# A change to a kernel

A Trainium2 kernel in raw Bass. Each change is traced through the code before it is run; then its result is given, and at the end why.

## The inputs

The reference program's inputs, by name, type and shape:

~~~text
x: float32 [4, 256, 256]
ctx_512: float32 [4, 256, 64]
L0_attn_q_kernel: float32 [256, 2048]
L0_attn_k_kernel: float32 [256, 512]
L0_attn_v_kernel: float32 [256, 512]
L0_attn_out_kernel: float32 [2048, 256]
L0_xattn_W_k: float32 [64, 64]
L0_xattn_b_k: float32 [64]
L0_xattn_ln_gamma: float32 [256]
L0_xattn_ln_beta: float32 [256]
L0_ffn_gate_w: float32 [256, 64]
L0_ffn_bias: float32 [64]
L0_ffn_w_gate: float32 [64, 256, 96]
L0_ffn_w_up: float32 [64, 256, 96]
L0_ffn_w_down: float32 [64, 96, 256]
L0_ffn_ws_gate: float32 [256, 96]
L0_ffn_ws_up: float32 [256, 96]
L0_ffn_ws_down: float32 [96, 256]
L1_attn_Wq: float32 [256, 1536]
L1_attn_Wk: float32 [256, 1536]
L1_attn_Wv: float32 [256, 384]
L1_attn_Wb: float32 [256, 12]
L1_attn_Wa: float32 [256, 12]
L1_attn_Wg: float32 [256, 384]
L1_attn_Wo: float32 [384, 256]
L1_attn_conv_wq: float32 [1536, 4]
L1_attn_conv_wk: float32 [1536, 4]
L1_attn_conv_wv: float32 [384, 4]
L1_attn_A_log: float32 [12]
L1_attn_dt_bias: float32 [12]
L1_attn_norm_w: float32 [32]
L1_xattn_Wq: float32 [2048, 256]
L1_xattn_w_kc_q: float32 [16, 128, 192]
L1_xattn_w_kc_kv: float32 [16, 128, 64]
L1_xattn_W_qr: float32 [16, 192, 64]
L1_xattn_W_kr: float32 [16, 64, 64]
L1_xattn_Wo: float32 [256, 2048]
L1_ffn_sim_matrix: float32 [256, 16]
L1_ffn_gates: float32 [16]
L1_ffn_q_proj: float32 [16, 256, 128]
L1_ffn_k_proj: float32 [16, 256, 128]
L1_ffn_v_proj: float32 [16, 256, 128]
L1_ffn_o_proj: float32 [16, 128, 256]
~~~

## The kernel

This version passes the check below. Parts that the changes do not touch are left out, as marked.

~~~python
from contextlib import ExitStack
import numpy as np
import concourse.bass as bass
from concourse import mybir
F32 = mybir.dt.float32
I32 = mybir.dt.int32
U32 = mybir.dt.uint32
ALU = mybir.AluOpType
ACT = mybir.ActivationFunctionType
AX = mybir.AxisListType.X
ds = bass.ds
P = 128
BATCH, SEQ, DIM, CTX = 4, 256, 256, 64
TOKENS = BATCH * SEQ
TILES = TOKENS // P
KC = DIM // P
LN_EPS = 1e-5
A_HEADS, A_KV, A_HD, A_WINDOW, A_CAP = 16, 4, 128, 128, 50.0
A_G = A_HEADS // A_KV
M_E, M_K, M_F, M_GROUPS, M_KG, M_SCALE = 64, 6, 96, 8, 4, 2.5
M_CAP = 2 * (2 * 128 * M_K // M_E)
D_H, D_K, D_V, D_CONV = 12, 128, 32, 4
X_H, X_K, X_CQ, X_R = 16, 128, 192, 64
X_HALF = X_CQ // 2
F_E, F_H = 16, 128
# ... lines 26 to 64 left out
class Env:
    def __init__(self, nc, ctx, at):
        self.nc, self.at = nc, at
        self.x = ctx.enter_context(nc.sbuf_tensor("x", [P, TILES, DIM], F32))
        self.xT = ctx.enter_context(nc.sbuf_tensor("xT", [P, KC, TOKENS], F32))
        self.const = ctx.enter_context(nc.sbuf_tensor("const", [P, sum(n for _, n in at.values())], F32))
    def c(self, name):
        off, n = self.at[name]
        return self.const[:, off:off + n]
# ... lines 74 to 79 left out
def tools(nc, ctx, tag):
# ... lines 81 to 85 left out
    def sb(name, shape, dt=F32):
        return ctx.enter_context(nc.sbuf_tensor(f"{tag}_{name}", shape, dt))
    def ps(name, shape, dt=F32):
        return ctx.enter_context(nc.psum_tensor(f"{tag}_{name}", shape, dt))
    def sem(name):
        own.append(nc.alloc_semaphore(f"{tag}_{name}"))
        return own[-1]
    return sb, ps, sem
def load_inputs(nc, env, x_in, const_in):
    with ExitStack() as ctx:
        sb, ps, sem = tools(nc, ctx, "load")
        loaded, turned, copied = sem("loaded"), sem("turned"), sem("copied")
        tp = ps("tp", [P, 4, 512])
        with nc.Block() as block:
            @block.sync
            def _(sp):
                sp.dma_start(env.x[:], x_in.rearrange("b (u p) c -> p (b u) c", p=P)).then_inc(loaded, 16)
                sp.dma_start(env.const[:], const_in).then_inc(loaded, 16)
                sp.wait_ge(loaded, 32)
            @block.tensor
            def _(pe):
                pe.wait_ge(loaded, 32)
                turn_x(pe, env, tp, turned, None)
            @block.vector
            def _(dve):
                for n in range(4):
                    dve.wait_ge(turned, n + 1)
                    dve.tensor_copy(env.xT[:, n // 2, 512 * (n % 2):512 * (n % 2) + 512], tp[:, n, :]).then_inc(copied, 1)
def turn_x(pe, env, tp, turned, tile_ready):
    for kc in range(KC):
        for th in range(2):
            for j in range(4):
                t = 4 * th + j
                if tile_ready is not None and kc == 0:
# ... lines 120 to 126 stand in the diff
        stats, mv = sb("stats", [P, TILES, 6]), sb("mv", [P, TILES, 2])
        var, rstd, half = sb("var", [P, TILES]), sb("rstd", [P, TILES]), sb("half", [P, TILES])
        tp = ps("tp", [P, 4, 512])
        stats_ready, mv_ready, var_ready, half_ready = sem("stats_ready"), sem("mv_ready"), sem("var_ready"), sem("half_ready")
        rstd_ready, tile_ready, turned, copied, stored = sem("rstd_ready"), sem("tile_ready"), sem("turned"), sem("copied"), sem("stored")
        with nc.Block() as block:
            @block.vector
            def _(dve):
                for c in range(2):
                    for t in range(H * c, H * c + H):
                        dve.bn_stats(stats[:, t, :], env.x[:, t, :]).then_inc(stats_ready, 1)
                    for t in range(H * c, H * c + H):
                        dve.wait_ge(stats_ready, t + 1)
                        dve.bn_aggr(mv[:, t, :], stats[:, t, :]).then_inc(mv_ready, 1)
                    dve.wait_ge(mv_ready, H * c + H)
                    dve.tensor_scalar(var[:, H * c:H * c + H], mv[:, H * c:H * c + H, 1], LN_EPS, None, ALU.add).then_inc(var_ready, 1)
                for t in range(TILES):
                    if t % H == 0:
                        dve.wait_ge(rstd_ready, t // H + 1)
                    dve.tensor_scalar(env.x[:, t, :], env.x[:, t, :], mv[:, t, 0:1], rstd[:, t:t + 1],
                                      ALU.subtract, ALU.mult).then_inc(tile_ready, 1)
                if out is None:
                    for n in range(0, 4, 2):
                        dve.wait_ge(turned, n + 1)
                        dve.tensor_copy(env.xT[:, n // 2, 0:512], tp[:, n, :]).then_inc(copied, 1)
            @block.gpsimd
            def _(pool):
                pool.memset(half[:], -0.5).then_inc(half_ready, 1)
                pool.wait_ge(half_ready, 1)
# ... lines 156 to 168 stand in the diff
                    turn_x(pe, env, tp, turned, tile_ready)
                @block.scalar
                def _(act):
                    for n in range(1, 4, 2):
                        act.wait_ge(turned, n + 1)
                        act.copy(env.xT[:, n // 2, 512:1024], tp[:, n, :]).then_inc(copied, 1)
            else:
                @block.sync
                def _(sp):
                    view = out.rearrange("b (u p) c -> p (b u) c", p=P)
                    for n in range(2):
                        sp.wait_ge(tile_ready, 4 * n + 4)
                        sp.dma_start(view[:, 4 * n:4 * n + 4, :], env.x[:, 4 * n:4 * n + 4, :]).then_inc(stored, 16)
                    sp.wait_ge(stored, 32)
def window_attention(nc, env, wq, wk, wv, wo):
    SCALE = float(A_HD) ** -0.5
# ... lines 185 to 189 left out
    with ExitStack() as ctx:
        sb, ps, sem = tools(nc, ctx, "wa")
# ... lines 192 to 197 left out
        rec, enc, encT = sb("rec", [P, 2, 2]), sb("enc", [P, 4, 2, A_HD]), sb("encT", [P, A_G, TOKENS])
        pj, lg, pv, po = ps("pj", [P, 2, 512]), ps("lg", [P, 2, 512]), ps("pv", [P, 2, 512]), ps("po", [P, 2, 512])
        w_loaded, wo_loaded = sem("w_loaded"), sem("wo_loaded")
        projected, logits_done, weighted_done, out_done = sem("projected"), sem("logits_done"), sem("weighted_done"), sem("out_done")
        cos_done, sin_done, v_copied, rec_done, normed, added = sem("cos_done"), sem("sin_done"), sem("v_copied"), sem("rec_done"), sem("normed"), sem("added")
        turned, enc_copied = sem("turned"), sem("enc_copied")
        rotated, mask_done, capped_done, exp_done = sem("rotated"), sem("mask_done"), sem("capped_done"), sem("exp_done")
        with nc.Block() as block:
            @block.sync
            def _(sp):
                with sp.Fori(0, A_KV) as g:
                    sp.wait_ge(projected, done(g, PJ, 0))
                    sp.dma_start(wqs[:], wq.rearrange("(k p) n -> p k n", p=P)[:, :, ds(g * (A_G * A_HD), A_G * A_HD)]).then_inc(w_loaded, 16)
                    sp.dma_start(wks[:], wk.rearrange("(k p) n -> p k n", p=P)[:, :, ds(g * A_HD, A_HD)]).then_inc(w_loaded, 16)
                    sp.dma_start(wvs[:], wv.rearrange("(k p) n -> p k n", p=P)[:, :, ds(g * A_HD, A_HD)]).then_inc(w_loaded, 16)
                    sp.wait_ge(out_done, done(g, TILES, 0))
                    sp.dma_start(wos[:], wo.rearrange("(g i p) n -> p g i n", p=P, i=A_G)[:, ds(g, 1), :, :].rearrange("p g i n -> p (g i) n")).then_inc(wo_loaded, 16)
            @block.tensor
            def _(pe):
                credit(pe, projected, logits_done, weighted_done, out_done, turned)
                with pe.Fori(0, A_KV) as g:
# ... lines 219 to 254 left out
                    def turn(j):
                        pe.wait_ge(normed, done(g, UN, 2 * j + 2))
                        if j == 0:
                            pe.wait_ge(added, done(g, TILES, 0))
                        else:
                            pe.wait_ge(enc_copied, done(g, UN // 2, j - 1))
                        for n in range(4):
                            mm = pe.transpose(po[:, j % 2, P * n:P * n + P], enc[:, (2 * j + n // 2) % 4, n % 2, :], env.c("ident"))
                        mm.then_inc(turned, 1)
# ... lines 264 to 278 left out
            def _(dve):
                credit(dve, cos_done, sin_done, v_copied, rec_done, normed, added)
                dve.memset(v[:, :, A_HD:A_HD + 1], 1.0)
                with dve.Fori(0, A_KV) as g:
# ... lines 283 to 292 left out
                    for u in range(UN):
                        tiles = pv[:, u % 2, :].rearrange("p (n c) -> p n c", n=2)
                        dve.wait_ge(weighted_done, done(g, UN, u + 1))
                        dve.reciprocal(rec[:, u % 2, :].rearrange("p (n o) -> p n o", o=1), tiles[:, :, A_HD:A_HD + 1]).then_inc(rec_done, 1)
                        dve.wait_ge(rec_done, done(g, UN, u + 1))
                        dve.wait_ge(turned, done(g, UN // 2, u // 2 - 1))
                        dve.tensor_tensor(enc[:, u % 4, :, :], tiles[:, :, 0:A_HD], rec[:, u % 2, :].rearrange("p (n o) -> p n o", o=1).to_broadcast([P, 2, A_HD]), ALU.mult).then_inc(normed, 1)
                    for t in range(TILES):
                        dve.wait_ge(out_done, done(g, TILES, t + 1))
                        dve.tensor_tensor(env.x[:, t, :], env.x[:, t, :], po[:, t % 2, 0:DIM], ALU.add).then_inc(added, 1)
            @block.gpsimd
            def _(pool):
                credit(pool, rotated, mask_done)
                with pool.Fori(0, A_KV) as g:
# ... lines 307 to 311 left out
                    for u in range(UN):
                        pool.wait_ge(exp_done, done(g, UN, u + 1))
# ... lines 314 to 316 left out
            def _(act):
                credit(act, capped_done, exp_done, enc_copied)
                def cap_and_exp(g, u):
                    act.wait_ge(logits_done, done(g, UN, u + 1))
                    act.activation(capped[:, u % 2, :], lg[:, u % 2, 0:384], ACT.Tanh, scale=SCALE / A_CAP).then_inc(capped_done, 1)
                    act.wait_ge(capped_done, done(g, UN, u + 1))
                    act.wait_ge(mask_done, done(g, UN, u - 1))
                    act.activation(probs[:, u % 2, :], capped[:, u % 2, :], ACT.Exp, scale=A_CAP).then_inc(exp_done, 1)
                def copy_turned(g, j):
                    b, i = divmod(2 * j, A_G)
                    act.wait_ge(turned, done(g, UN // 2, j + 1))
                    act.wait_ge(out_done, done(g, TILES, 0))
                    act.copy(encT[:, i:i + 2, SEQ * b:SEQ * b + SEQ], po[:, j % 2, :].rearrange("p (i t) -> p i t", i=2)).then_inc(enc_copied, 1)
                with act.Fori(0, A_KV) as g:
                    for u in range(UN + 3):
                        if u < UN:
# ... lines 333 to 443 stand in the diff
M_PAD, M_PAIR = 64, 64 + M_CAP
M_RANKS = 8
M_PLACES = TOKENS * M_RANKS
M_GOT = 5
M_LEAD = 12
class Experts:
    def __init__(self, nc, ctx, a, x_rows, placed):
        sb, _, sem = tools(nc, ctx, "mw")
        self.a, self.x_rows, self.placed = a, x_rows, placed
        self.w_gu = sb("gu", [P, M_RING, M_Q, 2, KC * M_F])
        self.w_d = sb("d", [M_F, M_RING, M_Q, DIM])
        self.rows = sb("rows", [P, M_PAIRS, DIM])
        self.wr, self.bias = sb("wr", [P, KC, M_E]), sb("bias", [P, M_E])
        self.wsg, self.wsu, self.wsd = sb("wsg", [P, KC, M_F]), sb("wsu", [P, KC, M_F]), sb("wsd", [M_F, DIM])
        self.router_loaded, self.shared_loaded, self.cleared, self.filled, self.kept = (
            sem(n) for n in ("router_loaded", "shared_loaded", "cleared", "filled", "kept"))
        self.gu_loaded, self.d_loaded = ([sem(f"{n}{s}") for s in range(M_RING)] for n in ("gu_loaded", "d_loaded"))
    def load_gate_up(self, sp, g):
        s = g % M_RING
        for j, name in enumerate(("L0_ffn_w_gate", "L0_ffn_w_up")):
            src = self.a[name].rearrange("e (p k) f -> p e (k f)", k=KC)
            sp.dma_start(self.w_gu[:, s, :, j, :], src[:, M_Q * g:M_Q * g + M_Q, :]).then_inc(self.gu_loaded[s], 16)
    def load_down(self, sp, g):
        s = g % M_RING
        src = self.a["L0_ffn_w_down"].rearrange("e f c -> f e c")
        sp.dma_start(self.w_d[:, s, :, :], src[:, M_Q * g:M_Q * g + M_Q, :]).then_inc(self.d_loaded[s], 16)
    def clear_source(self, pool):
        pool.memset(self.rows[:, 0:M_K, :], 0.0).then_inc(self.cleared, 1)
    def prefetch(self, sp):
        a = self.a
        sp.dma_start(self.wr[:], a["L0_ffn_gate_w"].rearrange("(k p) n -> p k n", p=P)).then_inc(self.router_loaded, 16)
        sp.dma_start(self.bias[:], a["L0_ffn_bias"].rearrange("(o d) -> o d", o=1).to_broadcast([P, M_E])).then_inc(self.router_loaded, 16)
# ... lines 476 to 484 left out
def routed_experts(nc, env, ew):
    G, GE, NG = M_GROUPS, M_E // M_GROUPS, M_GROUPS4
    A, B = slice(0, M_CAP), slice(M_PAD, M_PAIR)
    with ExitStack() as ctx:
        sb, ps, sem = tools(nc, ctx, "me")
# ... lines 490 to 507 left out
        op, hp, tp, ht = ps("op", [P, 2, 512]), ps("hp", [P, 2, 512]), ps("tp", [P, 2, 512]), ps("ht", [P, 2, 512])
# ... lines 509 to 513 left out
        x_turned, xs_copied, hidden, silu_done, prod_done, prod_turned, prod_copied, down_done, o_copied = (
# ... lines 515 to 518 left out
        with nc.Block() as block:
# ... lines 520 to 533 left out
            def _(pe):
# ... lines 535 to 552 left out
                def turn(g):
# ... lines 554 to 608 left out
                for n in range(4):
                    bank = (tp, ht)[n // 2]
# ... lines 611 to 614 left out
            def _(act):
# ... lines 616 to 623 left out
                def gate(g):
# ... lines 625 to 627 left out
                    view = hp[0:M_PAIR, g % 2, 0:4 * M_F].rearrange("p (j u f) -> p j u f", u=2, f=M_F)
# ... lines 629 to 638 left out
            def _(dve):
# ... lines 640 to 700 left out
                first, second = env.c("upto")[0:2 * M_CAP, M_CAP - 1:M_CAP], env.c("after")[0:2 * M_CAP, M_CAP - 1:M_CAP]
# ... lines 702 to 718 left out
                def product(g):
# ... lines 720 to 722 left out
                    view = hp[0:M_PAIR, g % 2, 0:4 * M_F].rearrange("p (j u f) -> p j u f", u=2, f=M_F)
# ... lines 724 to 780 left out
D_N = D_H * D_V
# ... lines 782 to 784 left out
        sb, ps, sem = tools(nc, ctx, "dp")
# ... lines 786 to 791 left out
        z, u, s, s2, poly, up2, sp_ = (sb(n, [P, TILES, D_H]) for n in ("z", "u", "s", "s2", "poly", "up2", "sp"))
        pj, tp, dec, ab = ps("pj", [P, 2, 512]), ps("tp", [P, 2, 512]), ps("dec", [P, 2, TILES * D_H]), ps("ab", [P, TILES, 2 * D_H])
        loaded, projected, raw_copied, conv_done, silu_done, turned, v_copied = (sem(n) for n in ("loaded", "projected", "raw_copied", "conv_done", "silu_done", "turned", "v_copied"))
# ... lines 795 to 799 left out
            def _(sp):
                sp.dma_start(wv[:], a["L1_attn_Wv"].rearrange("(k p) n -> p k n", p=P)).then_inc(loaded, 16)
                sp.dma_start(wab[:, :, 0:D_H], a["L1_attn_Wb"].rearrange("(k p) n -> p k n", p=P)).then_inc(loaded, 16)
                sp.dma_start(wab[:, :, D_H:2 * D_H], a["L1_attn_Wa"].rearrange("(k p) n -> p k n", p=P)).then_inc(loaded, 16)
                sp.dma_start(cw[:], a["L1_attn_conv_wv"].rearrange("(m p) k -> p m k", p=P)).then_inc(loaded, 16)
                sp.dma_start(dt_b[:], a["L1_attn_dt_bias"].rearrange("(o d) -> o d", o=1).to_broadcast([P, D_H])).then_inc(loaded, 16)
                sp.dma_start(a_log[:], a["L1_attn_A_log"].rearrange("(o d) -> o d", o=1).to_broadcast([P, D_H])).then_inc(loaded, 16)
# ... lines 807 to 890 left out
    EPS = 1e-6
# ... lines 892 to 894 left out
        sb, ps, sem = tools(nc, ctx, "dh")
# ... lines 896 to 902 left out
        nrm, gq, power = sb("nrm", [P, D_H, 2, N8]), sb("gq", [P, D_H, BATCH]), sb("power", [P, 2, N8])
# ... lines 904 to 915 left out
        pj, tp, lv, bd = ps("pj", [P, 2, 512]), ps("tp", [P, 2, 512]), ps("lv", [P, 2, 512]), ps("bd", [P, 2, 512])
# ... lines 917 to 920 left out
        turned, k0_copied, squared, summed, smalls, pow_done, gq_done = (
            sem(n) for n in ("turned", "k0_copied", "squared", "summed", "smalls", "pow_done", "gq_done"))
        gm_done, seg_done, exp_done, em_done, eb_done = (sem(n) for n in ("gm_done", "seg_done", "exp_done", "em_done", "eb_done"))
# ... lines 924 to 929 left out
        r_done, sol_done, dl0_done, de_done, s_done, o_done, s_copied, ks_done = (
            sem(n) for n in ("r_done", "sol_done", "dl0_done", "de_done", "s_done", "o_done", "s_copied", "ks_done"))
# ... lines 932 to 1428 left out
                    pool.tensor_tensor(E[a % 2][c][:], all4("after"), spread(by_cb(a, G_)[:, c, :], P), ALU.mult).then_inc(gm_done, 1)
# ... lines 1430 to 1461 left out
        sb, ps, sem = tools(nc, ctx, "df")
        wo_s, wg_s, nw = sb("wo", [P, 3, DIM]), sb("wg", [P, KC, D_N]), sb("nw", [P, 1])
        sq, ms, msc, rstd = sb("sq", [P, TILES, D_N]), sb("ms", [P, TILES * D_H]), sb("msc", [P, TILES * D_H]), sb("rstd", [P, TILES * D_H])
        gate, og, oT = sb("gate", [P, TILES, D_N]), sb("og", [P, TILES, D_N]), sb("oT", [P, 2, 3, P])
        tp, po, gp = ps("tp", [P, 2, 512]), ps("po", [P, 2, 512]), ps("gp", [P, 2, 512])
        loaded, g_loaded, weighted, squared, summed, scaled, inverted, rstd_done, normed, gate_done, gate_silu, gated, turned, copied, out_done, added = (
            sem(n) for n in ("loaded", "g_loaded", "weighted", "squared", "summed", "scaled", "inverted", "rstd_done", "normed", "gate_done", "gate_silu", "gated", "turned", "copied", "out_done", "added"))
# ... lines 1469 to 1471 left out
            def _(sp):
                sp.dma_start(wg_s[:], wg.rearrange("(k p) n -> p k n", p=P)).then_inc(g_loaded, 16)
                for q in range(P // D_V):
                    sp.dma_start(nw[D_V * q:D_V * q + D_V, :], norm_w.rearrange("(d o) -> d o", o=1)).then_inc(loaded, 16)
                sp.dma_start(wo_s[:], wo.rearrange("(m p) n -> p m n", p=P)).then_inc(loaded, 16)
# ... lines 1477 to 1509 left out
            def _(pool):
                for t in range(TILES):
                    pool.wait_ge(gate_silu, t + 1)
                    pool.wait_ge(normed, t + 1)
                    pool.tensor_tensor(og[:, t, :].rearrange("p (h d) -> p h d", d=D_V), o[:, :, t, :], gate[:, t, :].rearrange("p (h d) -> p h d", d=D_V), ALU.mult).then_inc(gated, 1)
# ... lines 1515 to 1546 left out
def latent_attention(nc, env, ctxT, wq, wkcq, wqrP, wkrT, wkv, woT):
    NH = 2
# ... lines 1549 to 1552 left out
        sb, ps, sem = tools(nc, ctx, "la")
        kraw, kprod, kcos = sb("kraw", [CTX, TOKENS]), sb("kprod", [CTX, BATCH, SEQ]), sb("kcos", [CTX, BATCH, SEQ])
        kvT, kvt = sb("kvT", [P, TOKENS]), sb("kvt", [P, TILES, CTX])
# ... lines 1556 to 1560 left out
        nmax, total, rec = sb("nmax", [P, NH, TILES]), sb("total", [P, NH, TILES]), sb("rec", [P, NH, TILES])
# ... lines 1562 to 1564 left out
        loaded, k_done, k_rot, kt_done, kt_copied, padded = (sem(n) for n in ("loaded", "k_done", "k_rot", "kt_done", "kt_copied", "padded"))
        w_loaded, absorbed, mo_done, qb_done, qc_done, sc_done, tr_done, cx_done, po_done = (
            sem(n) for n in ("w_loaded", "absorbed", "mo_done", "qb_done", "qc_done", "sc_done", "tr_done", "cx_done", "po_done"))
        absorbed_copied, qc_copied, exp_done, eT_copied = (sem(n) for n in ("absorbed_copied", "qc_copied", "exp_done", "eT_copied"))
        mo_copied, rope_done, max_done, rec_done, normed, cx_copied, added, rotated = (
            sem(n) for n in ("mo_copied", "rope_done", "max_done", "rec_done", "normed", "cx_copied", "added", "rotated"))
# ... lines 1571 to 1642 left out
                def turn(j, b, a):
                    u = BATCH * j + b
                    pe.wait_ge(normed, u + 1)
                    if 2 * u + a:
                        pe.wait_ge(eT_copied, 2 * u + a)
                    for l in range(2):
                        for n in range(2):
                            mm = pe.transpose(tr[:, P * (2 * l + n):P * (2 * l + n) + P], en[:, u % 2, a, n, P * l:P * l + P], env.c("ident"))
                    mm.then_inc(tr_done, 1)
                def attend(j, b):
                    u = BATCH * j + b
                    pe.wait_ge(eT_copied, 2 * u + 2)
                    if b % 2 == 0 and u:
                        pe.wait_ge(cx_copied, 2 * j + b // 2)
                    for l in range(2):
                        for a in range(NH):
                            mm = pe.matmul(cxp[CTX * a:CTX * a + CTX, SEQ * (b % 2):SEQ * (b % 2) + SEQ], kvt[:, 2 * b + l, :],
                                           eT[:, u % 2, a, 2 * l:2 * l + 2, :].rearrange("p n q -> p (n q)"), start=(l == 0), stop=(l == 1))
                    mm.then_inc(cx_done, 1)
# ... lines 1662 to 1891 left out
            def _(pool):
                for i in range(PAIRS):
                    for c in range(2):
                        for n in range(3):
                            pool.wait_ge(rope_done, 6 * i + 3 * c + max(n, 1) + 1)
                            if n == 0 and i >= 1:
                                pool.wait_ge(qc_done, 2 * (i - 1) + c + 1)
                            pool.tensor_tensor(qrot[:, c, n, :], prod[:, c, 2 * n, :], prod[:, c, 2 * n + 1, :], ALU.add).then_inc(rotated, 1)
# ... lines 1900 to 1902 left out
        sb, ps, sem = tools(nc, ctx, "fg")
        sim_s, sim2, thr_in, thr = sb("sim", [P, KC, F_E]), sb("sim2", [P, KC, F_E]), sb("thr_in", [P, F_E]), sb("thr", [P, F_E])
        xsq, xss = sb("xsq", [P, 2, DIM]), sb("xss", [P, TILES])
        norms, half, inv = sb("norms", [P, TILES + F_E]), sb("half", [P, TILES + F_E]), sb("inv", [P, TILES + F_E])
        lg, lpad, l8, lrep, fb = sb("lg", [P, TILES, F_E]), sb("lpad", [P, TILES, F_E + 8]), sb("l8", [P, TILES, 8]), sb("lrep", [P, TILES, F_E + 8]), sb("fb", [P, TILES, F_E])
        gated, on, cnt, idle, m, off = (sb("gated", [P, TILES, F_E]), sb("on", [P, TILES, F_E]), sb("cnt", [P, TILES]), sb("idle", [P, TILES]), sb("m", [P, TILES, F_E]), sb("off", [P, TILES, F_E]))
        mx, ex, tot, w = sb("mx", [P, TILES]), sb("ex", [P, TILES, F_E]), sb("tot", [P, TILES]), sb("w", [P, TILES, F_E])
        rp, tp = ps("rp", [P, TILES + 1, F_E]), ps("tp", [F_E, 2, 512])
        loaded, sim_sq, raw_done, sq_done, sig_done, pow_done, exp_done, turned, wT_copied, stored, norms_done, sub_done, w_done, step = (
            sem(n) for n in ("loaded", "sim_sq", "raw_done", "sq_done", "sig_done", "pow_done", "exp_done", "turned", "wT_copied", "stored", "norms_done", "sub_done", "w_done", "step"))
        with nc.Block() as block:
            @block.sync
            def _(sp):
                sp.dma_start(sim_s[:], sim.rearrange("(k p) n -> p k n", p=P)).then_inc(loaded, 16)
                sp.dma_start(thr_in[:], gates.rearrange("(o d) -> o d", o=1).to_broadcast([P, F_E])).then_inc(loaded, 16)
                sp.wait_ge(wT_copied, 2)
                sp.dma_start(w_table, wT[:]).then_inc(stored, 16)
                sp.wait_ge(stored, 16)
# ... lines 1921 to 1936 left out
            def _(act):
                act.wait_ge(loaded, 32)
                act.activation(thr[:], thr_in[:], ACT.Sigmoid).then_inc(sig_done, 1)
                for t in range(TILES):
                    if t >= 2:
                        act.wait_ge(sq_done, t - 1)
                    act.activation(xsq[:, t % 2, :], env.x[:, t, :], ACT.Square, accum_out=xss[:, t:t + 1]).then_inc(sq_done, 1)
                act.wait_ge(sub_done, 1)
                act.activation(ex[:], ex[:], ACT.Exp).then_inc(exp_done, 1)
            @block.gpsimd
            def _(pool):
                pool.wait_ge(norms_done, 1)
                pool.tensor_tensor(inv[:], norms[:], half[:], ALU.pow).then_inc(pow_done, 1)
# ... lines 1950 to 2000 left out
def mixed_attention(nc, env, w_table, wq, wk, wv, wo):
    SCALE = float(F_H) ** -0.5
    with ExitStack() as ctx:
        sb, ps, sem = tools(nc, ctx, "fa")
# ... lines 2005 to 2007 left out
        with ExitStack() as inner:
            sb, ps, sem = tools(nc, inner, "fp")
            w_s, xe = sb("w", [P, 2, 3, KC, F_H]), sb("xe", [P, 2, KC, TOKENS])
            acc = ps("acc", [P, 3, 2, 512])
            w_loaded, scaled, projected, copied = [sem("w_loaded0"), sem("w_loaded1")], sem("scaled"), sem("projected"), sem("copied")
# ... lines 2013 to 2015 left out
                def _(pool):
                    for first, count, s in ((0, 1, 0), (1, 1, 0), (2, 2, 1), (4, 4, 2), (8, 4, 2), (12, 4, 2)):
                        pool.dma_start(wb[:, first:first + count, :], w_table[first:first + count, :].rearrange("(o e) t -> o e t", o=1).to_broadcast([P, count, TOKENS])).then_inc(wb_loaded[s], 16)
                    pool.wait_ge(wb_loaded[2], 48)
                @block.sync
                def _(sp):
                    with sp.Fori(0, PAIRS) as i:
                        pair = sp.snap(i * 2)
                        for s in range(2):
                            sp.wait_ge(projected, done(i, 2, s - 1))
                            for m, w in enumerate((wq, wk, wv)):
                                sp.dma_start(w_s[:, s, m, :, :], w.rearrange("e (k p) h -> p e k h", p=P)[:, ds(pair + s, 1), :, :].rearrange("p e k h -> p (e k) h")).then_inc(w_loaded[s], 16)
# ... lines 2028 to 2062 left out
        with ExitStack() as inner:
            sb, ps, sem = tools(nc, inner, "fc")
            sm, mx, e, tot, rec, pn, pT = (sb("sm", [P, 2, 2, SEQ]), sb("mx", [P, TILES]), sb("e", [P, 2, 2, SEQ]), sb("tot", [P, TILES]),
                                           sb("rec", [P, TILES]), sb("pn", [P, 2, 2, SEQ]), sb("pT", [P, 2, 4, P]))
            nmx = sb("nmx", [P, TILES])
            tv, sc, tr, ap_ = ps("tv", [P, 2, 512]), ps("sc", [P, 2, 2, SEQ]), ps("tr", [P, 2, 512]), ps("ap", [P, 2, 512])
            v_turned, v_copied, sc_done, masked, max_done, scaled, exp_done, rec_done, normed, turned, copied, a_done, a_copied = (
                sem(n) for n in ("v_turned", "v_copied", "sc_done", "masked", "max_done", "scaled", "exp_done", "rec_done", "normed", "turned", "copied", "a_done", "a_copied"))
            q, k, v = qkv[:, 0, :], qkv[:, 1, :], qkv[:, 2, :]
            with nc.Block() as block:
# ... lines 2073 to 2123 left out
                def _(dve):
# ... lines 2125 to 2128 left out
                    for u in range(BATCH + 1):
                        if u < BATCH:
# ... lines 2131 to 2133 left out
                            for n in range(2):
                                for l in range(2):
                                    src = mask[:, P:SEQ] if l == n else mask[:, 0:P]
# ... lines 2137 to 2158 left out
        with ExitStack() as inner:
            sb, ps, sem = tools(nc, inner, "fo")
            w_s, ae = sb("w", [P, 2, DIM]), sb("ae", [P, 2, TOKENS])
            acc = ps("acc", [P, TILES, 512])
            w_loaded, scaled, out_done, added = [sem("w_loaded0"), sem("w_loaded1")], sem("scaled"), sem("out_done"), sem("added")
            PAIRS = F_E // 2
            with nc.Block() as block:
                @block.sync
                def _(sp):
                    with sp.Fori(0, PAIRS) as i:
                        pair = sp.snap(i * 2)
                        for s in range(2):
                            sp.wait_ge(out_done, done(i, 2, s - 1))
                            sp.dma_start(w_s[:, s, :].rearrange("p (o n) -> p o n", o=1), wo.rearrange("e p n -> p e n")[:, ds(pair + s, 1), :]).then_inc(w_loaded[s], 16)
                @block.vector
                def _(dve):
                    credit(dve, scaled)
                    with dve.Fori(0, PAIRS) as i:
                        for s in range(2):
                            dve.wait_ge(out_done, done(i, 2, s - 1))
                            dve.tensor_tensor(ae[:, s, :].rearrange("p (o t) -> p o t", o=1), aT[:].rearrange("p (o t) -> p o t", o=1), wb[:, ds(i * 2 + s, 1), :], ALU.mult).then_inc(scaled, 1)
                    dve.wait_ge(out_done, CREDIT + F_E)
                    for t in range(TILES):
                        dve.tensor_tensor(env.x[:, t, :], env.x[:, t, :], acc[:, t, 0:DIM], ALU.add).then_inc(added, 1)
                @block.tensor
                def _(pe):
                    credit(pe, out_done)
                    def expert(i, s, first, last):
                        pe.wait_ge(w_loaded[s], i * 16 + 16)
                        pe.wait_ge(scaled, done(i, 2, s + 1))
                        for t in range(TILES):
                            mm = pe.matmul(acc[:, t, 0:DIM], ae[:, s, P * t:P * t + P], w_s[:, s, :], start=first, stop=last)
# ... lines 2191 to 2197 left out
                    expert(PAIRS - 1, 1, False, True)
def mixture_attention(nc, env, a, w_table):
    with ExitStack() as ctx:
        wT = ctx.enter_context(nc.sbuf_tensor("f_wT", [F_E, TOKENS], F32))
        gate_projections(nc, env, a["L1_ffn_sim_matrix"], a["L1_ffn_gates"], w_table, wT)
        mixed_attention(nc, env, w_table, a["L1_ffn_q_proj"], a["L1_ffn_k_proj"], a["L1_ffn_v_proj"], a["L1_ffn_o_proj"])
def build(nc, a, const_at, out):
    x_rows = nc.dram_tensor("x_rows", [TOKENS, DIM], F32).ap()
    placed = nc.dram_tensor("placed", [TOKENS, M_RANKS * DIM], F32).ap()
    w_table = nc.dram_tensor("w_table", [F_E, TOKENS], F32).ap()
    delta_blocks = [nc.dram_tensor(f"delta_{n}", [P, 32 * 32], F32).ap() for n in ("a", "t", "tt")]
    with ExitStack() as ctx:
# ... lines 2210 to 2220 stand in the diff
        normalize(nc, env, "n3")
        latent_attention(nc, env, a["ctxT"], a["L1_xattn_Wq"], a["L1_xattn_w_kc_q"], a["L1_xattn_W_qrP"], a["L1_xattn_W_krT"], a["L1_xattn_w_kc_kv"], a["L1_xattn_WoT"])
        normalize(nc, env, "n4")
        mixture_attention(nc, env, a, w_table)
        normalize(nc, env, "n5", out)
def pair_columns(w):
    first, second = w[0::2], w[1::2]
    return np.concatenate([first[:, :, :X_HALF], second[:, :, :32], first[:, :, X_HALF:], second[:, :, X_HALF:P],
                           second[:, :, 32:X_HALF], second[:, :, P:]], 2)
def kernel(**inputs):
    import concourse.bacc as bacc
    from concourse.bass_utils import run_bass_kernel_spmd
    given = {k: np.asarray(v) for k, v in inputs.items()}
    turned = {
        "ctxT": given.pop("ctx_512").reshape(TOKENS, CTX).T,
        "L0_xattn_W_kT": given.pop("L0_xattn_W_k").T,
# ... lines 2237 to 2241 left out
    arrays = {k: np.ascontiguousarray(v) for k, v in {**given, **turned, "const": const}.items()}
    nc = bacc.Bacc("TRN2", target_bir_lowering=False, num_devices=1)
    a = {k: nc.dram_tensor(f"in_{k}", v.shape, mybir.dt.from_np(v.dtype), kind="ExternalInput").ap() for k, v in arrays.items()}
# ... lines 2245 to 2248 left out
~~~

## The check

Each version is built for the chip and then run in the instruction-level simulator with its race detector on. The run must end, and the outputs must be finite and agree with the reference within bounds. A version can fail by a data race, a semaphore race, a deadlock, NaN or inf, wrong values, a read of memory that it has not written, or a refusal by the build. The simulator fills memory that was never written with NaN and refuses most reads of bytes that still belong to an earlier tile. The race detector takes semaphore waits and drains, with what follows from them, as order. Queue order serves between TensorE's matmuls and transposes, except in the row-tile case below; on another engine it does not order a compute instruction's write after an earlier compute instruction's read, whatever the distance. It also counts as data races, when nothing orders them, two engines on one PSUM bank and 32-partition quadrant, reads included; two matmuls from different row tiles of one tiling mode into one bank and quadrant; and two Pool instructions in which different Q7 cores both read or both write the same 16 partitions, the cores being counted from each operand's start partition. A wait on an engine's compute instruction covers its earlier compute instructions. Most reads of SBUF or PSUM bytes last written under another tensor's name are refused, padding included.

## Change 1, to the kernel above

~~~diff
--- before.py
+++ after.py
@@ -120,7 +120,7 @@
                     pe.wait_ge(tile_ready, t + 1)
                 mm = pe.transpose(tp[:, 2 * kc + th, P * j:P * j + P], env.x[:, t, P * kc:P * kc + P], env.c("ident"))
             mm.then_inc(turned, 1)
-def normalize(nc, env, tag, out=None, ew=None):
+def normalize(nc, env, tag, out=None):
     with ExitStack() as ctx:
         sb, ps, sem = tools(nc, ctx, tag)
         H = TILES // 2
@@ -156,13 +156,6 @@
                 for c in range(2):
                     pool.wait_ge(var_ready, c + 1)
                     pool.tensor_tensor(rstd[:, H * c:H * c + H], var[:, H * c:H * c + H], half[:, H * c:H * c + H], ALU.pow).then_inc(rstd_ready, 1)
-            if ew is not None:
-                @block.sync
-                def _(sp):
-                    view = ew.x_rows.rearrange("(t p) c -> p t c", p=P)
-                    for n in range(2):
-                        sp.wait_ge(tile_ready, 4 * n + 4)
-                        sp.dma_start(view[:, 4 * n:4 * n + 4, :], env.x[:, 4 * n:4 * n + 4, :]).then_inc(ew.kept, 16)
             if out is None:
                 @block.tensor
                 def _(pe):
@@ -333,111 +326,199 @@
                             cap_and_exp(g, u)
                         if u >= 4 and u % 2 == 0:
                             copy_turned(g, (u - 4) // 2)
-def softmax_cross(nc, env, ew, ctxT, wkT, bk, gamma, beta):
-    SCALE, EPS = float(DIM) ** -0.5, 1e-6
+def cross_with_norms(nc, env, ew, ctxT, wkT, bk, gamma, beta):
+    SCALE, EPS, H = float(DIM) ** -0.5, 1e-6, TILES // 2
+    RING = 4
     with ExitStack() as ctx:
         sb, ps, sem = tools(nc, ctx, "xc")
         ctx_sb, w_sb, b_sb = sb("ctx", [CTX, TOKENS]), sb("w", [CTX, CTX]), sb("b", [CTX, 1])
         g_sb, be_sb = sb("g", [P, DIM]), sb("be", [P, DIM])
         kvT, kv, oT = sb("kvT", [CTX, TOKENS]), sb("kv", [P, TILES, CTX]), sb("oT", [CTX, TOKENS])
-        stats, mv, var, half, rstd = sb("stats", [P, TILES, 6]), sb("mv", [P, TILES, 2]), sb("var", [P, TILES]), sb("half", [P, TILES]), sb("rstd", [P, TILES])
-        n1, n2, n3, e = sb("n1", [P, 2, DIM]), sb("n2", [P, 2, DIM]), sb("n3", [P, 2, DIM]), sb("e", [P, 2, DIM])
+        half = sb("half", [P, TILES])
+        stats, mv, var, rstd = ([sb(f"{n}{j}", shape) for j in range(3)] for n, shape in
+                                (("stats", [P, TILES, 6]), ("mv", [P, TILES, 2]), ("var", [P, TILES]), ("rstd", [P, TILES])))
+        shift = sb("shift", [P, TILES])
+        n1, n2, n3, e = sb("n1", [P, RING, DIM]), sb("n2", [P, RING, DIM]), sb("n3", [P, RING, DIM]), sb("e", [P, RING, DIM])
         mx, total, rec = sb("mx", [P, TILES]), sb("total", [P, TILES]), sb("rec", [P, TILES])
-        kp, tp, sp_ = ps("kp", [CTX, 2, 512]), ps("tp", [P, 2, 512]), ps("sp", [P, 4, 512])
-        loaded, kv_done, biased, turned, kv_copied = sem("loaded"), sem("kv_done"), sem("biased"), sem("turned"), sem("kv_copied")
-        o_done, o_copied, sim_done, stats_done, aggr_done, var_done = sem("o_done"), sem("o_copied"), sem("sim_done"), sem("stats_done"), sem("aggr_done"), sem("var_done")
-        half_done, rstd_done, centered, scaled, shifted, max_done, exp_done, rec_done, added = (
-            sem("half_done"), sem("rstd_done"), sem("centered"), sem("scaled"), sem("shifted"), sem("max_done"), sem("exp_done"), sem("rec_done"), sem("added"))
+        kp, kt, tp = ps("kp", [P, 2, 512]), ps("kt", [P, 2, 512]), ps("tp", [P, 4, 512])
+        kv_loaded, affine_loaded, kv_done, biased, kv_turned, kv_copied = (
+            sem(n) for n in ("kv_loaded", "affine_loaded", "kv_done", "biased", "kv_turned", "kv_copied"))
+        half_done = sem("half_done")
+        stats_done, aggr_done, var_done, rstd_done = ([sem(f"{n}{j}") for j in range(3)] for n in ("stats_done", "aggr_done", "var_done", "rstd_done"))
+        tile_ready, turned, copied, o_done, o_copied, sim_done, shift_done = (
+            sem(n) for n in ("tile_ready", "turned", "copied", "o_done", "o_copied", "sim_done", "shift_done"))
+        centered, scaled, shifted, max_done, exp_done, rec_done, added = (
+            sem(n) for n in ("centered", "scaled", "shifted", "max_done", "exp_done", "rec_done", "added"))
+        tile2_ready, turned2, copied2 = sem("tile2_ready"), sem("turned2"), sem("copied2")
+        sim = lambda t: tp[:, t // 2, DIM * (t % 2):DIM * (t % 2) + DIM]
         with nc.Block() as block:
             @block.sync
             def _(sp):
-                sp.dma_start(ctx_sb[:], ctxT).then_inc(loaded, 16)
-                sp.dma_start(w_sb[:], wkT).then_inc(loaded, 16)
-                sp.dma_start(b_sb[:], bk.rearrange("(d o) -> d o", o=1)).then_inc(loaded, 16)
-                sp.dma_start(g_sb[:], gamma.rearrange("(o d) -> o d", o=1).to_broadcast([P, DIM])).then_inc(loaded, 16)
-                sp.dma_start(be_sb[:], beta.rearrange("(o d) -> o d", o=1).to_broadcast([P, DIM])).then_inc(loaded, 16)
+                sp.dma_start(ctx_sb[:], ctxT).then_inc(kv_loaded, 16)
+                sp.dma_start(w_sb[:], wkT).then_inc(kv_loaded, 16)
+                sp.dma_start(b_sb[:], bk.rearrange("(d o) -> d o", o=1)).then_inc(kv_loaded, 16)
+                sp.dma_start(g_sb[:], gamma.rearrange("(o d) -> o d", o=1).to_broadcast([P, DIM])).then_inc(affine_loaded, 16)
+                sp.dma_start(be_sb[:], beta.rearrange("(o d) -> o d", o=1).to_broadcast([P, DIM])).then_inc(affine_loaded, 16)
                 ew.prefetch(sp)
             @block.tensor
             def _(pe):
-                pe.wait_ge(loaded, 80)
+                pe.wait_ge(kv_loaded, 48)
                 for c in range(2):
-                    pe.matmul(kp[:, c, :], w_sb[:], ctx_sb[:, 512 * c:512 * c + 512], start=True, stop=True).then_inc(kv_done, 1)
+                    pe.matmul(kp[0:CTX, c, :], w_sb[:], ctx_sb[:, 512 * c:512 * c + 512], start=True, stop=True).then_inc(kv_done, 1)
                 pe.wait_ge(biased, 2)
                 for t in range(TILES):
-                    mm = pe.transpose(tp[:, 0, CTX * t:CTX * t + CTX], kvT[:, P * t:P * t + P], env.c("ident")[0:CTX, 0:CTX])
-                mm.then_inc(turned, 1)
+                    mm = pe.transpose(kt[:, 0, CTX * t:CTX * t + CTX], kvT[:, P * t:P * t + P], env.c("ident")[0:CTX, 0:CTX])
+                mm.then_inc(kv_turned, 1)
+                def turn(ready, bank, done_sem, th, kc):
+                    for j in range(4):
+                        t = 4 * th + j
+                        pe.wait_ge(ready, t + 1)
+                        mm = pe.transpose(bank[:, P * j:P * j + P], env.x[:, t, P * kc:P * kc + P], env.c("ident"))
+                    mm.then_inc(done_sem, 1)
+                def attend(c):
+                    pe.wait_ge(copied, 2 * c + 2)
+                    for b in range(2 * c, 2 * c + 2):
+                        for k in range(KC):
+                            mm = pe.matmul(kp[0:CTX, c, SEQ * (b % 2):SEQ * (b % 2) + SEQ], kv[:, 2 * b + k, :], env.xT[:, k, SEQ * b:SEQ * b + SEQ], start=(k == 0), stop=(k == KC - 1))
+                    mm.then_inc(o_done, 1)
+                def similar(c):
+                    pe.wait_ge(o_copied, c + 1)
+                    pe.wait_ge(copied, 4)
+                    for t in range(H * c, H * c + H):
+                        b = t // 2
+                        mm = pe.matmul(sim(t), oT[:, P * t:P * t + P], kvT[:, SEQ * b:SEQ * b + SEQ], start=True, stop=True)
+                        if t % 2:
+                            mm.then_inc(sim_done, 1)
+                for th in range(2):
+                    for kc in range(KC):
+                        turn(tile_ready, tp[:, 2 * th + kc, :], turned, th, kc)
                 pe.wait_ge(kv_copied, 1)
-                for b in range(BATCH):
-                    for k in range(KC):
-                        mm = pe.matmul(kp[:, b // 2, SEQ * (b % 2):SEQ * (b % 2) + SEQ], kv[:, 2 * b + k, :], env.xT[:, k, SEQ * b:SEQ * b + SEQ], start=(k == 0), stop=(k == KC - 1))
-                    mm.then_inc(o_done, 1)
-                for t in range(TILES):
-                    if t % 4 == 0:
-                        pe.wait_ge(o_copied, t // 4 + 1)
-                    if t >= 4:
-                        pe.wait_ge(centered, t - 3)
-                    b = t // 2
-                    pe.matmul(sp_[:, t % 4, 0:DIM], oT[:, P * t:P * t + P], kvT[:, SEQ * b:SEQ * b + SEQ], start=True, stop=True).then_inc(sim_done, 1)
+                attend(0)
+                attend(1)
+                similar(0)
+                similar(1)
+                for th in range(2):
+                    for kc in range(KC):
+                        turn(tile2_ready, (kp, kt)[th][:, kc, :], turned2, th, kc)
+            @block.scalar
+            def _(act):
+                act.wait_ge(kv_loaded, 48)
+                for c in range(2):
+                    act.wait_ge(kv_done, c + 1)
+                    act.activation(kvT[:, 512 * c:512 * c + 512], kp[0:CTX, c, :], ACT.Identity, bias=b_sb[:, 0:1]).then_inc(biased, 1)
+                act.wait_ge(kv_turned, 1)
+                act.copy(kv[:], kt[:, 0, :].rearrange("p (t d) -> p t d", d=CTX)).then_inc(kv_copied, 1)
+                for th in range(2):
+                    act.wait_ge(turned, 2 * th + 2)
+                    act.copy(env.xT[:, 1, 512 * th:512 * th + 512], tp[:, 2 * th + 1, :]).then_inc(copied, 1)
+                def center(t):
+                    act.wait_ge(shift_done, t // H + 1)
+                    if t >= RING:
+                        act.wait_ge(scaled, t - RING + 1)
+                    act.activation(n1[:, t % RING, :], sim(t), ACT.Identity, bias=shift[:, t:t + 1], scale=rstd[1][:, t:t + 1]).then_inc(centered, 1)
+                def power(t):
+                    act.wait_ge(max_done, t + 1)
+                    if t >= RING:
+                        act.wait_ge(added, t - RING + 1)
+                    act.activation(e[:, t % RING, :], n3[:, t % RING, :], ACT.Exp, bias=mx[:, t:t + 1], accum_out=total[:, t:t + 1]).then_inc(exp_done, 1)
+                for i in range(TILES + 3):
+                    if i < TILES:
+                        center(i)
+                    if i >= 3:
+                        power(i - 3)
+                act.wait_ge(o_done, 2)
+                for th in range(2):
+                    act.wait_ge(turned2, 2 * th + 2)
+                    act.copy(env.xT[:, 1, 512 * th:512 * th + 512], (kp, kt)[th][:, 1, :]).then_inc(copied2, 1)
+                view = ew.x_rows.rearrange("(t p) c -> p t c", p=P)
+                for n in range(2):
+                    act.wait_ge(tile2_ready, H * n + H)
+                    act.dma_start(view[:, H * n:H * n + H, :], env.x[:, H * n:H * n + H, :]).then_inc(ew.kept, 16)
             @block.vector
             def _(dve):
+                def statistics(j, t, src):
+                    dve.bn_stats(stats[j][:, t, :], src).then_inc(stats_done[j], 1)
+                def moments(j, c, eps):
+                    for t in range(H * c, H * c + H):
+                        dve.wait_ge(stats_done[j], t + 1)
+                        dve.bn_aggr(mv[j][:, t, :], stats[j][:, t, :]).then_inc(aggr_done[j], 1)
+                    dve.wait_ge(aggr_done[j], H * c + H)
+                    dve.tensor_scalar(var[j][:, H * c:H * c + H], mv[j][:, H * c:H * c + H, 1], eps, None, ALU.add).then_inc(var_done[j], 1)
+                def scale(j, t, ready):
+                    if t % H == 0:
+                        dve.wait_ge(rstd_done[j], t // H + 1)
+                    dve.tensor_scalar(env.x[:, t, :], env.x[:, t, :], mv[j][:, t, 0:1], rstd[j][:, t:t + 1], ALU.subtract, ALU.mult).then_inc(ready, 1)
                 for c in range(2):
-                    dve.wait_ge(kv_done, c + 1)
-                    dve.tensor_scalar(kvT[:, 512 * c:512 * c + 512], kp[:, c, :], b_sb[:, 0:1], None, ALU.add).then_inc(biased, 1)
-                dve.wait_ge(turned, 1)
-                dve.tensor_copy(kv[:], tp[:, 0, :].rearrange("p (t d) -> p t d", d=CTX)).then_inc(kv_copied, 1)
+                    for t in range(H * c, H * c + H):
+                        statistics(0, t, env.x[:, t, :])
+                    moments(0, c, LN_EPS)
+                for t in range(TILES):
+                    scale(0, t, tile_ready)
+                for th in range(2):
+                    dve.wait_ge(turned, 2 * th + 1)
+                    dve.tensor_copy(env.xT[:, 0, 512 * th:512 * th + 512], tp[:, 2 * th, :]).then_inc(copied, 1)
                 for c in range(2):
-                    dve.wait_ge(o_done, 2 * c + 2)
-                    dve.tensor_copy(oT[:, 512 * c:512 * c + 512], kp[:, c, :]).then_inc(o_copied, 1)
-                def first(t):
-                    dve.wait_ge(sim_done, t + 1)
-                    dve.bn_stats(stats[:, t, :], sp_[:, t % 4, 0:DIM]).then_inc(stats_done, 1)
-                    dve.wait_ge(stats_done, t + 1)
-                    dve.bn_aggr(mv[:, t, :], stats[:, t, :]).then_inc(aggr_done, 1)
-                    dve.wait_ge(aggr_done, t + 1)
-                    dve.tensor_scalar(var[:, t:t + 1], mv[:, t, 1:2], SCALE * SCALE, EPS, ALU.mult, ALU.add).then_inc(var_done, 1)
-                def second(t):
-                    dve.wait_ge(rstd_done, 2 * t + 2)
-                    if t >= 2:
-                        dve.wait_ge(scaled, t - 1)
-                    dve.tensor_scalar(n1[:, t % 2, :], sp_[:, t % 4, 0:DIM], mv[:, t, 0:1], rstd[:, t:t + 1], ALU.subtract, ALU.mult).then_inc(centered, 1)
+                    dve.wait_ge(o_done, c + 1)
+                    dve.tensor_copy(oT[:, 512 * c:512 * c + 512], kp[0:CTX, c, :]).then_inc(o_copied, 1)
+                for c in range(2):
+                    for t in range(H * c, H * c + H):
+                        dve.wait_ge(sim_done, t // 2 + 1)
+                        statistics(1, t, sim(t))
+                    moments(1, c, EPS / (SCALE * SCALE))
+                for c in range(2):
+                    dve.wait_ge(rstd_done[1], c + 1)
+                    dve.scalar_tensor_tensor(shift[:, H * c:H * c + H], mv[1][:, H * c:H * c + H, 0], -1.0, rstd[1][:, H * c:H * c + H], ALU.mult, ALU.mult).then_inc(shift_done, 1)
+                def largest(t):
                     dve.wait_ge(shifted, t + 1)
-                    dve.tensor_reduce(mx[:, t:t + 1], n3[:, t % 2, :], AX, ALU.max, negate=True).then_inc(max_done, 1)
-                def third(t):
+                    dve.tensor_reduce(mx[:, t:t + 1], n3[:, t % RING, :], AX, ALU.max, negate=True).then_inc(max_done, 1)
+                def finish(t):
                     dve.wait_ge(exp_done, t + 1)
                     dve.reciprocal(rec[:, t:t + 1], total[:, t:t + 1]).then_inc(rec_done, 1)
                     dve.wait_ge(rec_done, t + 1)
-                    dve.scalar_tensor_tensor(env.x[:, t, :], e[:, t % 2, :], rec[:, t:t + 1], env.x[:, t, :], ALU.mult, ALU.add).then_inc(added, 1)
-                for i in range(TILES + 2):
+                    dve.scalar_tensor_tensor(env.x[:, t, :], e[:, t % RING, :], rec[:, t:t + 1], env.x[:, t, :], ALU.mult, ALU.add).then_inc(added, 1)
+                for i in range(TILES + 3):
                     if i < TILES:
-                        first(i)
-                    if 1 <= i <= TILES:
-                        second(i - 1)
-                    if i >= 2:
-                        third(i - 2)
+                        largest(i)
+                    if 2 <= i < TILES + 2:
+                        finish(i - 2)
+                    if i >= 3:
+                        dve.wait_ge(added, i - 2)
+                        statistics(2, i - 3, env.x[:, i - 3, :])
+                    if i == H + 2:
+                        moments(2, 0, LN_EPS)
+                moments(2, 1, LN_EPS)
+                for t in range(H):
+                    scale(2, t, tile2_ready)
+                dve.wait_ge(o_done, 2)
+                dve.wait_ge(turned2, 1)
+                dve.tensor_copy(env.xT[:, 0, 0:512], kp[:, 0, :]).then_inc(copied2, 1)
+                for t in range(H, TILES):
+                    scale(2, t, tile2_ready)
+                dve.wait_ge(turned2, 3)
+                dve.tensor_copy(env.xT[:, 0, 512:1024], kt[:, 0, :]).then_inc(copied2, 1)
             @block.gpsimd
             def _(pool):
+                def root(j, c):
+                    pool.wait_ge(var_done[j], c + 1)
+                    pool.tensor_tensor(rstd[j][:, H * c:H * c + H], var[j][:, H * c:H * c + H], half[:, H * c:H * c + H], ALU.pow).then_inc(rstd_done[j], 1)
+                pool.memset(half[:], -0.5).then_inc(half_done, 1)
                 ew.clear_source(pool)
-                pool.memset(half[:], -0.5).then_inc(half_done, 1)
                 pool.wait_ge(half_done, 1)
-                pool.wait_ge(loaded, 80)
-                for t in range(TILES):
-                    pool.wait_ge(var_done, t + 1)
-                    pool.tensor_tensor(rstd[:, t:t + 1], var[:, t:t + 1], half[:, t:t + 1], ALU.pow).then_inc(rstd_done, 1)
-                    pool.wait_ge(rstd_done, 2 * t + 1)
-                    pool.tensor_scalar(rstd[:, t:t + 1], rstd[:, t:t + 1], SCALE, None, ALU.mult).then_inc(rstd_done, 1)
+                root(0, 0)
+                root(0, 1)
+                pool.wait_ge(affine_loaded, 32)
+                root(1, 0)
+                root(1, 1)
+                for t in range(TILES):
                     pool.wait_ge(centered, t + 1)
-                    pool.tensor_tensor(n2[:, t % 2, :], n1[:, t % 2, :], g_sb[:], ALU.mult).then_inc(scaled, 1)
+                    pool.tensor_tensor(n2[:, t % RING, :], n1[:, t % RING, :], g_sb[:], ALU.mult).then_inc(scaled, 1)
                     pool.wait_ge(scaled, t + 1)
-                    if t >= 2:
-                        pool.wait_ge(exp_done, t - 1)
-                    pool.tensor_tensor(n3[:, t % 2, :], n2[:, t % 2, :], be_sb[:], ALU.add).then_inc(shifted, 1)
-            @block.scalar
-            def _(act):
-                for t in range(TILES):
-                    act.wait_ge(max_done, t + 1)
-                    if t >= 2:
-                        act.wait_ge(added, t - 1)
-                    act.activation(e[:, t % 2, :], n3[:, t % 2, :], ACT.Exp, bias=mx[:, t:t + 1], accum_out=total[:, t:t + 1]).then_inc(exp_done, 1)
+                    if t >= RING:
+                        pool.wait_ge(exp_done, t - RING + 1)
+                    pool.tensor_tensor(n3[:, t % RING, :], n2[:, t % RING, :], be_sb[:], ALU.add).then_inc(shifted, 1)
+                    if t == TILES - 2:
+                        root(2, 0)
+                root(2, 1)
 NEG = -1.0e30
 M_Q, M_GROUPS4, M_RING = 4, 16, 8
 M_PAIRS = M_E // 2
@@ -2210,11 +2291,9 @@
         env = Env(nc, ctx, const_at)
         load_inputs(nc, env, a["x"], a["const"])
         window_attention(nc, env, a["L0_attn_q_kernel"], a["L0_attn_k_kernel"], a["L0_attn_v_kernel"], a["L0_attn_out_kernel"])
-        normalize(nc, env, "n0")
         with ExitStack() as held:
             ew = Experts(nc, held, a, x_rows, placed)
-            softmax_cross(nc, env, ew, a["ctxT"], a["L0_xattn_W_kT"], a["L0_xattn_b_k"], a["L0_xattn_ln_gamma"], a["L0_xattn_ln_beta"])
-            normalize(nc, env, "n1", ew=ew)
+            cross_with_norms(nc, env, ew, a["ctxT"], a["L0_xattn_W_kT"], a["L0_xattn_b_k"], a["L0_xattn_ln_gamma"], a["L0_xattn_ln_beta"])
             routed_experts(nc, env, ew)
         normalize(nc, env, "n2")
         delta_attention(nc, env, a, *delta_blocks)
~~~

### Trace

1. The hunks in order.
   - `normalize` loses `ew` and its sync block, which stored `env.x` to `x_rows` with `ew.kept` (2 × 16).
   - `softmax_cross` becomes `cross_with_norms`, one block holding norm 0, the cross attention and norm 1. Its PSUM is `kp` (2 banks), `kt` (2), `tp` (4). Rings `n1/n2/n3/e` go from 2 to 4 slots. `stats/mv/var/rstd` are tripled.
   - Sync: `loaded` splits into `kv_loaded` and `affine_loaded`.
   - Tensor: `turn`, `attend`, `similar`, and a second turning into `kp`/`kt`.
   - Scalar: bias, half of the xT copies (`copied`, `copied2`), `center`, `power`, and the `x_rows` DMAs.
   - Vector: three sets of statistics, `shift`, the other xT copies.
   - Pool: `root`, scale and shift.
   - `build`: the two `normalize` calls around the cross attention go.

2. Space. PSUM is 2 + 2 + 4 = 8 banks of 2 KiB, exactly the file. The four rings grow from 8 KiB to 16 KiB per partition and the small statistics by under 1 KiB. The total cannot be formed, because the `const` width and some tensors are omitted, but the growth is small.

3. Loads. `kv_loaded` gets 3 × 16 = 48; PE and ACT wait for 48. `affine_loaded` gets 32, and Pool waits for 32 before using `g_sb` and `be_sb`. Each wait needs every increment, so neither is ambiguous. `ew.kept` still receives 32, now from ACT, which the Trainium skill's DMA page allows as an issuing engine. Its waits are left out, but the total is unchanged.

4. First use of `kp` and `kt`. PE writes `kp[0:CTX, c]`, ACT reads at `kv_done` c+1 and increments `biased`, and PE waits for 2. Eight transposes fill `kt[:, 0]` (8 × 64 = 512 columns), then ACT copies at `kv_turned` 1. `attend` rewrites `kp` after `biased` 2, so the move from 64-row to 128-row operands is ordered through ACT. This closes.

5. Norm 0 and turning. The vector engine scales tiles 0..7, giving `tile_ready` 1..8. PE order is th0/kc0, th0/kc1, th1/kc0, th1/kc1, into `tp` banks 0, 1, 2, 3, with `turned` 1..4. The vector engine copies banks 0 and 2 after `turned` 1 and 3. ACT copies banks 1 and 3 after `turned` 2 and 4. Copies and writes meet no common bank without a wait.

6. Who increments `copied`? Two engines do. ACT has `act.copy(env.xT[:, 1, 512 * th:...]).then_inc(copied, 1)` for th 0 and 1. The vector engine has `dve.tensor_copy(env.xT[:, 0, 512 * th:...]).then_inc(copied, 1)` for th 0 and 1. The total is 4. PE then runs `attend(0)` with `pe.wait_ge(copied, 2 * c + 2)`, which is 2. It reads `env.xT[:, k, SEQ * b:...]` for b = 0, 1 and k = 0, 1: columns 0..511 of both halves. It needs ACT th0 and the vector engine's th0. Can other increments give 2?
   - ACT th1 needs `turned` 4, which needs `tile_ready` 8. The vector engine's th0 copy is queued after the scale of tile 7 and needs `turned` 1.
   - Nothing makes ACT th1 wait for that th0 copy. After tile 7, PE can finish its last turns and ACT both copies while the vector copy is unfinished. ACT alone then brings `copied` to 2.
   - Conversely, the vector engine's th0 and th1 need `turned` 1 and 3. ACT th0 could still be unfinished, so two vector increments also reach 2.
   So the wait of 2 is met by different pairs, and some pairs leave part of xT columns 0..511 unordered with the matmul's read. The engines are independent processors, as the Trainium skill's big-picture page says. Does an earlier PE wait cover it? The last PE waits before it are `tile_ready` 8 and `kv_copied` 1. The first covers only vector work up to the scale of tile 7; the second is an ACT copy before its xT copies. Neither closes it.

7. `attend(1)` waits for 4, the full total, and `similar` repeats 4; those are sound. The fault is confined to `attend(0)`.

8. `similar(c)`: waits `o_copied` c+1, single writer, `oT` columns 512c. `tp` bank t//2 gets two 256-column outputs, then `sim_done`. The vector engine waits `t // 2 + 1`, so bank 0 is finished before its read. `tp` copies were read out before the overwrite (`copied` 4). `center` reads `tp` only after `shift_done`, queued behind all eight statistics reads, so ACT and the vector engine do not share a bank at once.

9. Values. `shift` = −mean·rstd with rstd = (var + EPS/SCALE²)^−0.5. The old form was SCALE·(SCALE²·var + EPS)^−0.5, which is the same. `Identity` with scale and bias gives (sim − mean)·rstd.

10. Rings at t = 4. `center(4)` rewrites `n1[0]` after `scaled` 1. `n2[0]` is rewritten by Pool after its wait for `scaled` 4, which covers the earlier add of tile 2 and so of tile 0. `n3[0]` is rewritten after `exp_done` 1, and `power(0)` itself waited for `max_done` 1, covering `largest(0)`. `e[0]` is rewritten after `added` 1. At t = 7 the same offsets give 4, 4, 4. These close.

11. Deadlock? ACT runs center 0..3, power(0), center(4), power(1), and so on. The vector engine's `finish(0)` at i = 2 needs power(0), which needs only `max_done` 1. At i = 6 it needs `exp_done` 5: power(4), after center(7), which needs `scaled` 4. Pool's `root(2, 0)` at t = 6 stands behind the shift of tile 6 and needs `var_done[2]` 1, issued at i = 6 once tile 3's statistics exist. Pool's tile 7 follows. No cycle appears.

12. Second turning. `kp` was read by the vector engine up to `o_copied` 2 and `kt` by ACT up to `kv_copied` 1, both waited by PE. xT is rewritten after `o_done` 2 on both engines. `copied2` has two incrementers but no printed wait. The vector engine waits for `turned2` 1 after scaling tiles 0..3, and PE needs only `tile2_ready` 4 there, so this proceeds. The DMAs wait for `tile2_ready` 4 and 8. In-place `env.x` updates come after `o_done`, which is after the transposes that read it.

13. Ranking. The only fault is `copied` in `attend(0)`. Its threshold of 2 out of 4 is shared by two engines with nothing ordering their increments. The ambiguity is structural on every schedule. The underlying xT data race exists too, but it is a consequence of the wait that different increments can satisfy. The forecast is a semaphore race at `pe.wait_ge(copied, 2)`, with a data-race report as the next likeliest form.

Verdict before the run: it fails with a semaphore race (chance of passing: 5 in 100).

### Result

The version failed with a semaphore race.

~~~text
SemaphoreRace: DVE (I-1425) increments semaphore 142:xc_copied from 2 to 3 and is not ordered after PE (I-1267)'s wait for it >= 2, which can be met by Activation (I-1330) (incremented it to 2) and also by this update: on hardware the wait may pass after either.
~~~

## Trying a fix

Step 6 found this: the message's PE wait for `xc_copied` >= 2 is `attend(0)`'s, met by Activation's raise to 2 or by DVE's late update. A repair can count each copier separately, keeping `attend(0)` able to start before the second half's copies.

~~~diff
--- before.py
+++ after.py
@@ -351,4 +351,5 @@
             sem(n) for n in ("centered", "scaled", "shifted", "max_done", "exp_done", "rec_done", "added"))
         tile2_ready, turned2, copied2 = sem("tile2_ready"), sem("turned2"), sem("copied2")
+        act_copied = sem("act_copied")
         sim = lambda t: tp[:, t // 2, DIM * (t % 2):DIM * (t % 2) + DIM]
         with nc.Block() as block:
@@ -377,5 +378,6 @@
                     mm.then_inc(done_sem, 1)
                 def attend(c):
-                    pe.wait_ge(copied, 2 * c + 2)
+                    pe.wait_ge(copied, c + 1)
+                    pe.wait_ge(act_copied, c + 1)
                     for b in range(2 * c, 2 * c + 2):
                         for k in range(KC):
@@ -384,5 +386,6 @@
                 def similar(c):
                     pe.wait_ge(o_copied, c + 1)
-                    pe.wait_ge(copied, 4)
+                    pe.wait_ge(copied, 2)
+                    pe.wait_ge(act_copied, 2)
                     for t in range(H * c, H * c + H):
                         b = t // 2
@@ -411,5 +414,5 @@
                 for th in range(2):
                     act.wait_ge(turned, 2 * th + 2)
-                    act.copy(env.xT[:, 1, 512 * th:512 * th + 512], tp[:, 2 * th + 1, :]).then_inc(copied, 1)
+                    act.copy(env.xT[:, 1, 512 * th:512 * th + 512], tp[:, 2 * th + 1, :]).then_inc(act_copied, 1)
                 def center(t):
                     act.wait_ge(shift_done, t // H + 1)
~~~

Each semaphore now has one incrementing engine, so c + 1 on both names exactly the two halves of `env.xT` that `attend(c)` reads. `similar` waits for 2 and 2, the totals, so no wait is left unreachable. One more semaphore is needed, a small risk. `copied2` also has two writers but no printed wait. The larger risk is another fault that the first report hid, in the rings or in left-out lines; the printed waits close there. Chance of passing: 84 in 100.

The patched version passed the check.

The pass confirms that one semaphore per copier, each with one incrementing engine, removes the race and that no second fault was hidden; the patched version was not run on a chip. The patch cures the fault and adds no more order than needed: `attend(0)` still starts without the second half's copies. The hunk in `similar` was not tested alone. `copied2` is still raised by two engines, and needs mending only if a wait on part of its total is added.

## Why change 1 failed

The check's message shows a wait that a later, uncounted update could also meet. Such an update is safe when it is ordered after the wait, or after the increments that the wait counted; it races when it is ordered after neither. Here nothing orders the vector engine's update after the wait of 2 or after Activation's increment that met it. Before the change, no printed wait read `copied`: norm 0 filled `env.xT` in a block of its own, which ended before the cross attention's block began.

A chip could be harmed. The Trainium skill's big-picture page says that engines run in parallel and synchronize only through semaphores, so the matmuls could read a half of `env.xT` before it is copied (not run).

The trace in hindsight. The forecast was right, and step 6 decided it: it found the pairs that meet the wait of 2 and showed that neither the wait on `tile_ready` 8 nor that on `kv_copied` 1 helps. The data race on `env.xT` that steps 6 and 13 name as a consequence was not reported; the patched version removes it with the same split.

Step 3 rests on left-out waits for `ew.kept`, and step 2 could not form the SBUF total. The patched version's pass settles both for the simulator, along with the deadlock doubt of step 11 and the ring reuse of step 10, since the patch leaves those lines alone.

To carry over. When a change splits a set of copies between two engines that increment one semaphore, check each wait below the full total: ask whether another set of increments reaches it, and whether each increment that the wait does not count is ordered after the wait or after the increments that it counts.
